# A change to a kernel

A Trainium2 kernel in raw Bass. Each change is traced through the code before it is run; then its result is given, and at the end why.

## The inputs

From the reference program:

~~~python
kernel_name = 'mk_seq_postln_d1_jaxref_r8_557d6e'
~~~

The reference program's inputs, by name, type and shape:

~~~text
L0_attn_x: float32 [8, 512, 128]
L0_attn_Wq: float32 [128, 128]
L0_attn_Wk: float32 [128, 64]
L0_attn_Wv: float32 [128, 64]
L0_attn_Wo: float32 [128, 128]
L0_attn_lambda_q1: float32 [4]
L0_attn_lambda_k1: float32 [4]
L0_attn_lambda_q2: float32 [4]
L0_attn_lambda_k2: float32 [4]
L0_attn_rms_w: float32 [8]
L0_ffn_router_w: float32 [128, 8]
L0_ffn_router_b: float32 [8]
L0_ffn_w1: float32 [8, 128, 1024]
L0_ffn_w2: float32 [8, 512, 128]
~~~

## The kernel

This version passes the check below. Parts that the changes do not touch are left out, as marked.

~~~python
import math
from contextlib import ExitStack
import numpy as np
import concourse.bass as bass
from concourse import mybir
F32 = mybir.dt.float32
BF16 = mybir.dt.bfloat16
U32 = mybir.dt.uint32
I32 = mybir.dt.int32
ALU = mybir.AluOpType
ACT = mybir.ActivationFunctionType
AX = mybir.AxisListType
B, T, E = 8, 512, 128
P = 128
H, KVH = 16, 8
HD = E // H // 2
NI = T // P
NX = 8
FFN = 512
NF = FFN // P
LAMBDA_INIT = 0.8 - 0.6 * math.exp(-0.3 * 12)
# ... lines 22 to 24 left out
Q_PART = [0, 0, 0, 1, 1, 2]
K_PART = [0, 1, 2, 0, 1, 0]
TERMS = len(Q_PART)
L = 64
NB = T // L
MROW = 2 * TERMS * HD
VW = 2 * HD + 1
SUPER = KVH // 2
NS = B * SUPER
CH = [0, 8, 1, 7, 2, 6, 3, 5, 4]
NC = len(CH)
NU = 2 * NC
# ... lines 37 to 43 left out
SLOT = 256
NSLOT = B * T // SLOT + NX - 1
NTILE = B * T // P
# ... lines 47 to 55 stand in the diff
        if slot == t and 0 <= g - lag < NS:
            found.append((name, g - lag))
    for slot, name, lag in BATCH_USES:
# ... lines 59 to 62 left out
def rings():
    nat, st, nat_out, st_out = {}, {}, 0, 0
    nat_at, st_at = [], []
# ... lines 66 to 74 stand in the diff
                    st_out += 1
                    st_at.append(st_out)
            for name, n in uses(g, t):
# ... lines 78 to 81 left out
                else:
                    st[name, n] = len(st_at)
                    st_out += 2 if name == "v" else 1
# ... lines 85 to 115 stand in the diff
        lam_s = sb("lam_s", [P, 4, HD])
        lam_p = sb("lam_p", [P, 2, HD])
        lam_d = sb("lam_d", [P, 4])
        lam_n = sb("lam_n", [P, 1])
        rms_s = sb("rms_s", [P, 1])
        rms_c = sb("rms_c", [P, 1])
        rw_s = sb("rw_s", [P, NX])
# ... lines 123 to 130 stand in the diff
        apart = sb("apart", [P, 2, 3, NB, 2, L], BF16)
        v_aug = sb("v_aug", [P, 2, KVH, NB, 32])
        qd = sb("qd", [P, KVH, T], BF16)
        kd = sb("kd", [P, KVH, T], BF16)
        qz = sb("qz", [P, KVH, NB, 2, L], BF16)
        kz = sb("kz", [P, KVH, NB, 2, L], BF16)
        mr = sb("mr", [P, 2, 2, NC, 2 * NB])
# ... lines 138 to 142 left out
        prob = work[:, :].rearrange("p (i r t) -> p i r t", i=NC, r=2)
# ... lines 144 to 156 left out
        xn = sb("xn", [P, NI, E])
# ... lines 158 to 191 left out
        bag2 = sb("bag2", [P, 2, SLOT // P, 2])
# ... lines 193 to 205 stand in the diff
        s_azero = sem("s_azero")
        s_mzero = sem("s_mzero")
        s_vzero = sem("s_vzero")
        s_lam = sem("s_lam")
# ... lines 210 to 216 stand in the diff
        s_stored = [sem("s_stored_q"), sem("s_stored_k")]
        s_vaug = sem("s_vaug")
        s_qz = [sem(f"s_qz{i}") for i in range(SUPER)]
        s_kz = [sem(f"s_kz{i}") for i in range(SUPER)]
        s_nat = sem("s_nat")
        s_nfree = sem("s_nfree")
# ... lines 223 to 226 left out
        s_st = sem("s_st")
        s_sfree = sem("s_sfree")
# ... lines 229 to 266 left out
        def wait(eng, s, n):
            if not isinstance(n, int) or n > 0:
                eng.wait_ge(s, n)
        def nat_wait(eng, no):
            if no >= NAT_RING:
                eng.wait_ge(s_nfree, NAT_OUT[no - NAT_RING])
        def st_wait(eng, no):
            if no >= ST_RING:
                eng.wait_ge(s_sfree, ST_OUT[no - ST_RING])
# ... lines 276 to 313 stand in the diff
                wait(sp, s_sfree, ST_OUT[ST_NO["turn_max", s]])
                sp.dma_start(max_rows[s].rearrange("v r q k j l -> (v r q k) (j l)"), mturn[:, :]).then_inc(s_mw, 16)
            def max_in(s):
                q = s % SUPER
                wait(sp, s_mw, 16 * (s + 1))
                for r in range(2):
                    for v in range(2):
                        sp.dma_start(qd[L * r + MROW:L * r + MROW + 6, 2 * q + v, :]
# ... lines 322 to 350 stand in the diff
                        load_apart(sp, qz, b, 0, q, r, s_qz[q])
                else:
                    wait(sp, s_written[1], STORED * (b + 1))
                    load_dense(sp, kd, b, 1, q, s_qz[q])
            def key_operands(s):
                b, q = s // SUPER, s % SUPER
                if s >= SUPER:
                    wait(sp, s_st, ST_NO["exp", s - SUPER, NU - 1] + 1)
                wait(sp, s_written[0], STORED * (b + 1))
                wait(sp, s_stored[1], STORED * (b + 1))
# ... lines 361 to 369 stand in the diff
                if 0 <= g - 1 < NS:
# ... lines 371 to 389 left out
                if b is not None and b + 1 < B:
                    wait(sp, s_nfree, NAT_OUT[NAT_NO["wo", b]])
                    sp.dma_start(xn[:, :, :], x[(b + 1) * T:(b + 2) * T, :].rearrange("(i p) d -> p i d", p=P))\
                        .then_inc(s_xn, 16)
# ... lines 394 to 399 left out
                sp.wait_ge(s_outs[par], 32 * ((NSLOT + 1 - par) // 2))
# ... lines 401 to 407 stand in the diff
                i, r = CH[u // 2], u % 2
                bk, lo = nat_bank(s, u), L * r
                if 0 < i < NB:
                    pe.matmul(bk[:, :].rearrange("p (n t) -> p n t", t=L)[:, NB - 1 - i:NB:i, :],
                              ident_h[lo:lo + L, :], mask_h[lo:lo + L, :], start=True, stop=True)
                else:
                    pe.matmul(bk[:, T - L:T], ident_h[lo:lo + L, :], mask_h[lo:lo + L, 0:L], start=True, stop=True)
            def nat_a(s, u):
                i, r = CH[u // 2], u % 2
# ... lines 417 to 431 stand in the diff
                if 0 < i < NB:
                    pe.matmul(bk[:, :].rearrange("p (n t) -> p n t", t=L)[:, 0:NB - i + 1:NB - i, :],
# ... lines 434 to 436 left out
            def st_a(s, u):
                i, r = CH[u // 2], 1 - u % 2
                bk, lo, kv, wa = st_bank(s, u), L * r, 2 * (s % SUPER), L * (NB - i)
# ... lines 440 to 443 left out
            def st_b_(s, u):
                i, r = CH[u // 2], 1 - u % 2
                bk, lo, kv, wa = st_bank(s, u), L * r, 2 * (s % SUPER) + 1, L * (NB - i)
                pe.matmul(bk[:, wa:T], kz[lo:lo + L, kv, NB - i].rearrange("p j l -> p (j l)"), qd[lo:lo + L, kv, wa:T],
                          start=False, stop=True, skip_group_check=True).then_inc(s_st, 1)
            def scores(g, u):
                i = CH[u // 2]
                has_nat, has_st = g < NS, 0 <= g - LAG < NS
# ... lines 452 to 465 stand in the diff
                    nat_a(g, u)
                if has_st and i < NB:
# ... lines 468 to 472 left out
            def pv(s, step):
                kv, vb = 2 * (s % SUPER), (s // SUPER) % 2
                of = STEPS[step]
                wait(pe, s_sfree, ST_OUT[ST_NO["exp", s, 2 * max(of) + 1]])
                if step == 0:
                    wait(pe, s_ot, s)
                    if s % SUPER == 0 and s:
                        wait(pe, s_sfree, ST_OUT[ST_NO["v", s // SUPER]])
                for v in range(2):
                    pos = of[v]
                    kb = CH[pos] if v == 0 else NB - CH[pos]
                    for r in range(2):
                        t = 2 * v + r
                        cols = prob[:, pos, r, 0:T - L * kb] if v == 0 else prob[:, pos, r, L * kb:T]
# ... lines 487 to 495 stand in the diff
                                  xt_s[:, n, :, :].rearrange("p j l -> p (j l)"), wv_s[:, :], start=True, stop=True)
                return m
# ... lines 498 to 504 stand in the diff
                    bk, done = st_b[no % ST_RING], s_st
                    st_wait(pe, no)
                if name == "turn_max":
                    wait(pe, s_msp, 4 * (n + 1))
# ... lines 509 to 514 stand in the diff
                elif name == "turn_attn":
                    wait(pe, s_post, 4 * n + 4)
                    for i in range(NI):
# ... lines 518 to 523 stand in the diff
                                      start=True, stop=True)
                elif name == "turn_x1":
# ... lines 526 to 528 left out
                elif name == "router":
                    wait(pe, s_sfree, ST_OUT[ST_NO["turn_x1", n]])
                    for i in range(NI):
                        m = pe.matmul(bk[:, i * NX:(i + 1) * NX], x1t[:, i * P:(i + 1) * P], rw_s[:, :],
                                      start=True, stop=True)
# ... lines 534 to 553 stand in the diff
                        scores(g, u)
# ... lines 555 to 600 left out
            slots(pe, slot)
# ... lines 602 to 610 stand in the diff
                wait(act, s_st, no + 1)
# ... lines 612 to 618 stand in the diff
                                         src[L * j:L * j + L, :].rearrange("p (n k v) -> p k n v", k=KVH, v=2 * HD),
                                         ACT.Copy).then_inc(done, 1)
            def take(name, n):
                if name in FOR_DVE:
                    return
                no = ST_NO[name, n]
                bk = st_b[no % ST_RING]
# ... lines 626 to 630 left out
                if name == "turn_max":
                    wait(act, s_mw, 16 * n)
                    dst, src = mturn[:, :], bk[0:96, 0:P // 2].bitcast(BF16)
                elif name == "turn_ot":
                    q = n % SUPER
                    if q == 0 and n:
                        wait(act, s_post, 4 * (n // SUPER - 1) + 1)
                    dst = on_s[:, :, 2 * q:2 * q + 2, :, :].rearrange("p i k r c -> p i (k r) c")
# ... lines 639 to 644 stand in the diff
            def take_ot(s):
# ... lines 646 to 660 stand in the diff
                for t in range(NC):
# ... lines 662 to 671 left out
            def normalise(j, k, n):
                wait(act, s_rs2, 3 * (j + 1))
                wait(act, s_outs[n % 2], 32 * (2 * k + n // 2))
                for a in range(SLOT // P):
                    nc.scalar.activation(ynorm[:, n % 2, a, :], ymix[:, n % 2, a, :], ACT.Identity,
                                         bias=shift2[:, n % 2, a:a + 1],
                                         scale=rstd2[:, n % 2, a:a + 1]).then_inc(s_norm, 1)
            def slot(j, k, n):
                for f in range(NF):
                    wait(act, s_h, NF * j + f + 1)
                    wait(act, s_u, NF * (j - 1) + f + 1)
                    nc.scalar.activation(sa[:, f, :], banks[f][:, 0:SLOT], ACT.Silu).then_inc(s_silu, 1)
# ... lines 684 to 687 left out
                normalise(j, j // RING, j % RING)
# ... lines 689 to 717 stand in the diff
                wait(pool, s_mt, 2 * (s + 1))
                if s:
                    wait(pool, s_sfree, ST_OUT[ST_NO["turn_max", s - 1]])
                nc.gpsimd.tensor_copy(msplit[:, :, 0], src).then_inc(s_msp, 1)
                wait(pool, s_msp, n + 1)
                nc.gpsimd.tensor_tensor(mrest[:, :], src, msplit[:, :, 0], ALU.subtract).then_inc(s_msp, 1)
# ... lines 724 to 764 left out
            def layer_norm(b):
# ... lines 766 to 768 left out
                nc.gpsimd.tensor_scalar(vare[:, :], bag[:, :, 1], LN_EPS, None, ALU.add).then_inc(s_rstd, 1)
# ... lines 770 to 772 left out
                for i in range(NI):
# ... lines 774 to 789 stand in the diff
                            over_total(b)
# ... lines 791 to 838 left out
        def _(dve):
# ... lines 840 to 882 stand in the diff
                wait(dve, s_newton, n)
                V.tensor_reduce(ss[:, :], sq[:, :, :], AX.X, ALU.add).then_inc(s_ss, 1)
                wait(dve, s_ss, 2 * b + 1)
                V.tensor_scalar(ss[:, :], ss[:, :], 2 * HD * RMS_EPS, None, ALU.add).then_inc(s_ss, 1)
                wait(dve, s_ss, 2 * b + 2)
                V.tensor_scalar(nv[:, :], ss[:, :], -0.5, None, ALU.mult).then_inc(s_newton, 1)
                V.tensor_scalar(nint[:, :], ss[:, :].bitcast(I32), 1, None, ALU.logical_shift_right)\
                    .then_inc(s_newton, 1)
# ... lines 891 to 906 stand in the diff
            def take(name, n):
# ... lines 908 to 914 stand in the diff
                    wait(dve, s_x1, 4 * n)
                    V.tensor_tensor(res[:, :, :], bk[:, :].rearrange("p (i d) -> p i d", i=NI), xn[:, :, :],
                                    ALU.add).then_inc(s_nfree, 1)
                    wait(dve, s_nfree, NAT_OUT[no])
# ... lines 919 to 924 left out
                elif name == "router":
                    V.tensor_tensor(logit[:, NI * n:NI * n + NI, :],
# ... lines 927 to 951 stand in the diff
                        V.reciprocal(rl[:, :], on_s[:, :, :, :, :].rearrange("p i k r (j v) -> p (i k r j) v", v=VW)
                                     [:, :, 2 * HD]).then_inc(s_rl, 1)
                        wait(dve, s_rl, 2 * b + 1)
                        second = rl[:, :].rearrange("p (n j) -> p n j", j=2)[:, :, 1]
                        V.tensor_scalar(second, second, lam_n[:, 0:1], None, ALU.mult).then_inc(s_rl, 1)
# ... lines 957 to 1052 left out
def kernel(L0_attn_x, L0_attn_Wq, L0_attn_Wk, L0_attn_Wv, L0_attn_Wo, L0_attn_lambda_q1, L0_attn_lambda_k1,
           L0_attn_lambda_q2, L0_attn_lambda_k2, L0_attn_rms_w, L0_ffn_router_w, L0_ffn_router_b, L0_ffn_w1,
           L0_ffn_w2):
    import ml_dtypes
    import concourse.bacc as bacc
# ... lines 1058 to 1064 stand in the diff
    k_swap = ((kv * 2 + j) * HD + (d ^ 2)).ravel()
# ... lines 1066 to 1076 stand in the diff
    iota = np.concatenate([np.broadcast_to(iota, (P, iota.size)), np.arange(P, dtype=f)[:, None], rows], 1)
    pad = np.zeros((NSLOT * SLOT, XW), f)
    pad[:, E + 1] = B * T + np.arange(NSLOT * SLOT)
# ... lines 1080 to 1089 stand in the diff
        "lam": np.concatenate([np.asarray(a) for a in (L0_attn_lambda_q1, L0_attn_lambda_k1, L0_attn_lambda_q2,
                                                       L0_attn_lambda_k2)]),
        "rms": np.tile(np.asarray(L0_attn_rms_w), H)[:, None],
# ... lines 1093 to 1102 stand in the diff
    nc = bacc.Bacc("TRN2", target_bir_lowering=False, num_devices=1)
    args = [nc.dram_tensor(k, v.shape, mybir.dt.from_np(v.dtype), kind="ExternalInput").ap()
            for k, v in arrays.items()]
    args.append(nc.dram_tensor("out_dram", (B * T + NSLOT * SLOT, E), F32, kind="ExternalOutput").ap())
# ... lines 1107 to 1109 left out
~~~

## The check

Each version is built for the chip and then run in the instruction-level simulator with its race detector on. The run must end, and the outputs must be finite and agree with the reference within bounds. A version can fail by a data race, a semaphore race, a deadlock, NaN or inf, wrong values, a read of memory that it has not written, or a refusal by the build. The simulator fills memory that was never written with NaN and refuses most reads of bytes that still belong to an earlier tile.

## Change 1, to the kernel above

~~~diff
--- before.py
+++ after.py
@@ -47,9 +47,9 @@
 RING = 4
 XW = E + 2
 PAIR_USES = [(2, "turn_max", 1), (4, "turn_ot", 3)]
-BATCH_USES = [(6, "q", -4), (8, "q_swap", -4), (6, "k", -3), (8, "k_swap", -3), (2, "v", -1),
-              (6, "turn_attn", 10), (8, "wo", 10), (6, "turn_x1", 11), (8, "router", 11)]
-FOR_DVE = ("q", "q_swap", "k", "k_swap", "wo", "router")
+BATCH_USES = [(6, "q", -4), (6, "k", -3), (2, "v", -1), (6, "turn_attn", 10), (8, "wo", 10), (6, "turn_x1", 11),
+              (8, "router", 11)]
+FOR_DVE = ("wo", "router")
 def uses(g, t):
     found = []
     for slot, name, lag in PAIR_USES:
@@ -66,9 +66,10 @@
     for g in range(PHASES):
         for t in range(NC):
             if g < NS:
-                nat["max", g, t] = len(nat_at)
-                nat_out += 1
-                nat_at.append(nat_out)
+                for u in (2 * t, 2 * t + 1):
+                    nat["max", g, u] = len(nat_at)
+                    nat_out += 1
+                    nat_at.append(nat_out)
             if 0 <= g - LAG < NS:
                 for u in (2 * t, 2 * t + 1):
                     st["exp", g - LAG, u] = len(st_at)
@@ -85,31 +86,28 @@
                     st_at.append(st_out)
     return nat, st, nat_at, st_at
 NAT_NO, ST_NO, NAT_OUT, ST_OUT = rings()
-NAT_RING, ST_RING = 2, 3
-def build(nc, xT, x, wq, wv, wo, lam, rms, router_w, router_b, w12, c_rope, c_ident, c_mask, c_tri, c_iota,
-          c_spare, c_pad, out):
+NAT_RING, ST_RING = 4, 3
+def build(nc, xT, x, wq, wv, wo, lam, rms, router_w, router_b, w12, c_rope, c_sign, c_ident, c_mask, c_tri, c_iota,
+          c_minus, c_pad, out):
     with ExitStack() as ctx:
         def sb(name, shape, dt=F32):
             return ctx.enter_context(nc.sbuf_tensor(name, shape, dt))
         def bank(name, width=512):
             return ctx.enter_context(nc.psum_tensor(name, [P, width], F32))
-        def two_banks(name):
-            return ctx.enter_context(nc.psum_tensor(name, [P, 2, 512], F32))
         def sem(name):
             return ctx.enter_context(nc.semaphore(name))
-        qk_parts = nc.dram_tensor("qk_parts", (B, 2, TERMS, 2, 2, HD, KVH, T), BF16).ap()
-        qk_apart = nc.dram_tensor("qk_apart", (B, 2, TERMS, 2, 2, HD, KVH, 2 * T), BF16).ap()
+        qk_parts = nc.dram_tensor("qk_parts", (B, 2, TERMS, 4, 2, HD // 2, KVH, T), BF16).ap()
+        qk_apart = nc.dram_tensor("qk_apart", (B, 2, TERMS, 4, 2, HD // 2, KVH, 2 * T), BF16).ap()
         max_rows = nc.dram_tensor("max_rows", (NS, 2, 2, NB, 3, 2, L), BF16).ap()
         x_sorted = nc.dram_tensor("x_sorted", (NSLOT * SLOT, XW), F32).ap()
         rope = sb("rope", [P, 4, T])
         ident = sb("ident", [P, P])
-        ident_b = sb("ident_b", [P, P], BF16)
-        ident_h = sb("ident_h", [P, P], BF16)
-        mask_h = sb("mask_h", [P, 2 * L], BF16)
-        turned_h = sb("turned_h", [P, 2 * L], BF16)
+        bits = sb("bits", [P, 4, P], BF16)
+        ident_b, ident_h, mask_h, turned_h = (bits[:, i, :] for i in range(4))
         tri = sb("tri", [P, 2, P])
         iota = sb("iota", [P, 16 + NSLOT + NX + 1 + NTILE])
         wq_s = sb("wq_s", [P, 4, P])
+        sign = sb("sign", [P, 2, P])
         wv_s = sb("wv_s", [P, KVH * 2 * HD])
         wo_s = sb("wo_s", [P, P])
         wo_n = sb("wo_n", [P, P])
@@ -123,8 +121,7 @@
         rb_s = sb("rb_s", [P, NX])
         half = sb("half", [P, NI])
         xt_s = sb("xt_s", [P, NB, 2, L])
-        rot1 = sb("rot1", [P, 2, T])
-        rot2 = sb("rot2", [P, 2, T])
+        xr = sb("xr", [P, 4, T])
         rot = sb("rot", [P, 2, T])
         rest = sb("rest", [P, 2, T])
         parts = sb("parts", [P, 2, 3, T], BF16)
@@ -193,13 +190,16 @@
         var2 = sb("var2", [P, 2, SLOT // P])
         rstd2 = sb("rstd2", [P, 2, SLOT // P])
         shift2 = sb("shift2", [P, 2, SLOT // P])
-        nat_b = [two_banks(f"nat{i}") for i in range(NAT_RING)]
-        banks = [nat_b[i // 2][:, i % 2, :] for i in range(4)] + [bank(f"bank{i}") for i in range(4, 8)]
-        st_b, pv_b = banks[4:7], banks[7]
-        s_w = sem("s_w")
+        banks = [bank(f"bank{i}") for i in range(8)]
+        nat_b, st_b, pv_b = banks[0:4], banks[4:7], banks[7]
+        s_wq = sem("s_wq")
+        s_wv = sem("s_wv")
+        s_bits = sem("s_bits")
+        s_sign = sem("s_sign")
         s_rope = sem("s_rope")
         s_const = sem("s_const")
-        s_spare = sem("s_spare")
+        s_minus = sem("s_minus")
+        s_clear = sem("s_clear")
         s_xt = sem("s_xt")
         s_xn = sem("s_xn")
         s_half = sem("s_half")
@@ -210,7 +210,7 @@
         s_lexp = sem("s_lexp")
         s_won = sem("s_won")
         s_first = sem("s_first")
-        s_turned = [sem("s_turned_q"), sem("s_turned_k")]
+        s_xr = sem("s_xr")
         s_split = [sem("s_split_q"), sem("s_split_k")]
         s_written = [sem("s_written_q"), sem("s_written_k")]
         s_apart = [sem("s_apart_q"), sem("s_apart_k")]
@@ -276,38 +276,33 @@
         def batch_of(g, lag):
             b = (g - lag) // SUPER
             return b if (g - lag) % SUPER == 0 and 0 <= b < B else None
-        consts = [(ident[:, :], c_ident), (ident_b[:, :], c_mask[:, 0:P]), (wo_s[:, :], wo),
-                  (tri[:, :, :], c_tri), (iota[:, :], c_iota),
-                  (lam_s[:, :, :].rearrange("p a d -> p (a d)"), lam.partition_broadcast(P)),
-                  (rw_s[:, :], router_w), (rms_s[:, :], rms), (rb_s[:, :], router_b.partition_broadcast(P))]
+        consts = [(ident[:, :], c_ident), (wo_s[:, :], wo),
+                  (lam_s[:, :, :].rearrange("p a d -> p (a d)"), lam.partition_broadcast(P)), (rms_s[:, :], rms),
+                  (rw_s[:, :], router_w), (rb_s[:, :], router_b.partition_broadcast(P)),
+                  (tri[:, :, :], c_tri), (iota[:, :], c_iota)]
         ALL_CONST = 16 * len(consts)
         def write_parts(eng, bn, a):
-            wait(eng, s_split[a], 5 * bn + 5)
+            wait(eng, s_split[a], 4 * bn + 4)
             for term, part in enumerate((Q_PART, K_PART)[a]):
-                eng.dma_start(qk_parts[bn, a, term].rearrange("j r d k t -> (j r d k) t"),
+                eng.dma_start(qk_parts[bn, a, term].rearrange("g r d k t -> (g r d k) t"),
                               parts[:, a, part, :]).then_inc(s_written[a], 16)
         def write_apart(eng, bn, a):
             wait(eng, s_apart[a], 2 * bn + 2)
             for term, part in enumerate((Q_PART, K_PART)[a]):
-                eng.dma_start(qk_apart[bn, a, term].rearrange("j r d k t -> (j r d k) t"),
+                eng.dma_start(qk_apart[bn, a, term].rearrange("g r d k t -> (g r d k) t"),
                               apart[:, a, part, :, :, :].rearrange("p n j l -> p (n j l)"))\
                     .then_inc(s_stored[a], 16)
         def load_dense(eng, dst, bn, a, q, done):
             for r in range(2):
                 eng.dma_start(dst[L * r:L * r + MROW, 2 * q:2 * q + 2, :].rearrange("p k t -> p (k t)"),
                               qk_parts[bn, a, :, :, r, :, 2 * q:2 * q + 2, :]
-                              .rearrange("m j d k t -> (m j) d (k t)")).then_inc(done, 16)
+                              .rearrange("m g d k t -> (m g) d (k t)")).then_inc(done, 16)
         def load_apart(eng, dst, bn, a, q, r, done):
             eng.dma_start(dst[L * r:L * r + MROW, 2 * q:2 * q + 2, :, :, :].rearrange("p k n j l -> p (k n j l)"),
                           qk_apart[bn, a, :, :, r, :, 2 * q:2 * q + 2, :]
-                          .rearrange("m j d k t -> (m j) d (k t)")).then_inc(done, 16)
+                          .rearrange("m g d k t -> (m g) d (k t)")).then_inc(done, 16)
         STORED = 16 * TERMS
         LOADED = 16 * 4
-        spare = [(dst[L * r + MROW:L * r + L], n) for dst, n in ((qz[:, :, :, :, :].rearrange("p k n j l -> p (k n j l)"), 0),
-                                                                 (kd[:, :, :].rearrange("p k t -> p (k t)"), 0),
-                                                                 (kz[:, :, :, :, :].rearrange("p k n j l -> p (k n j l)"), 1),
-                                                                 (qd[:, :, :].rearrange("p k t -> p (k t)"), 0))
-                 for r in range(2)]
         @block.sync
         def _(sp):
             def max_out(s):
@@ -322,29 +317,11 @@
                                      .rearrange("p (q l) -> p q l", l=L),
                                      max_rows[s, v, r].rearrange("q k j l -> (k j) q l")).then_inc(s_mrow[q], 16)
             sp.dma_start(xt_s[:, :, :, :], xT[:, 0]).then_inc(s_xt, 16)
-            sp.dma_start(wq_s[:, :, :], wq).then_inc(s_w, 16)
-            sp.dma_start(wv_s[:, :], wv).then_inc(s_w, 16)
-            sp.dma_start(ident_h[:, :], c_mask[:, P:2 * P]).then_inc(s_w, 16)
-            sp.dma_start(mask_h[:, :], c_mask[:, 2 * P:3 * P]).then_inc(s_w, 16)
-            sp.dma_start(turned_h[:, :], c_mask[:, 3 * P:4 * P]).then_inc(s_w, 16)
-            for dst, src in consts:
-                sp.dma_start(dst, src).then_inc(s_const, 16)
-            sp.dma_start(xn[:, :, :], x[0:T, :].rearrange("(i p) d -> p i d", p=P)).then_inc(s_xn, 16)
-            write_apart(sp, 0, 0)
-            write_parts(sp, 0, 1)
-            write_parts(sp, 0, 0)
-            write_apart(sp, 0, 1)
-            wait(sp, s_stored[0], STORED)
-            for r in range(2):
-                load_apart(sp, qz, 0, 0, 0, r, s_qz[0])
-            wait(sp, s_written[1], STORED)
-            load_dense(sp, kd, 0, 1, 0, s_qz[0])
-            wait(sp, s_first, 5)
-            sp.dma_start(xt_s[:, :, :, :], xT[:, 1]).then_inc(s_xt, 16)
+            sp.dma_start(bits[:, :, :], c_mask).then_inc(s_bits, 16)
             def row_operands(s, dst):
                 b, q = s // SUPER, s % SUPER
                 if s >= SUPER:
-                    wait(sp, s_nat, NAT_NO["max", s - SUPER, NC - 1] + 1)
+                    wait(sp, s_nat, NAT_NO["max", s - SUPER, NU - 1] + 1)
                 if dst is qz:
                     wait(sp, s_stored[0], STORED * (b + 1))
                     for r in range(2):
@@ -361,9 +338,19 @@
                 load_dense(sp, qd, b, 0, q, s_kz[q])
                 for r in range(2):
                     load_apart(sp, kz, b, 1, q, r, s_kz[q])
+            write_apart(sp, 0, 0)
+            row_operands(0, qz)
+            write_parts(sp, 0, 0)
+            write_apart(sp, 0, 1)
             row_operands(1, qz)
             row_operands(1, kd)
+            sp.wait_ge(s_clear, 4)
+            for r in range(2):
+                sp.dma_start(kz[L * r + MROW:L * r + MROW + 6, :, :, :, :].rearrange("p k n j l -> p (k n j l)"),
+                             c_minus).then_inc(s_minus, 16)
             key_operands(0)
+            wait(sp, s_first, 3)
+            sp.dma_start(xt_s[:, :, :, :], xT[:, 1]).then_inc(s_xt, 16)
             for g in range(PHASES):
                 if g == 0:
                     sp.dma_start(x_sorted, c_pad).then_inc(s_xzero, 16)
@@ -401,7 +388,7 @@
         @block.tensor
         def _(pe):
             def nat_bank(s, u):
-                return nat_b[NAT_NO["max", s, u // 2] % NAT_RING][:, u % 2, :]
+                return nat_b[NAT_NO["max", s, u] % NAT_RING]
             def st_bank(s, u):
                 return st_b[ST_NO["exp", s, u] % ST_RING]
             def nat_mask(s, u):
@@ -417,15 +404,14 @@
                 bk, lo, kv, wa = nat_bank(s, u), L * r, 2 * (s % SUPER), L * (NB - i)
                 m = pe.matmul(bk[:, 0:wa], qz[lo:lo + L, kv, NB - 1 - i].rearrange("p j l -> p (j l)"),
                               kd[lo:lo + L, kv, 0:wa], start=False, stop=True, skip_group_check=True)
-                if i == 0 and u % 2:
+                if i == 0:
                     m.then_inc(s_nat, 1)
             def nat_b_(s, u):
                 i, r = CH[u // 2], u % 2
                 bk, lo, kv, wa = nat_bank(s, u), L * r, 2 * (s % SUPER) + 1, L * (NB - i)
-                m = pe.matmul(bk[:, wa:T], qz[lo:lo + L, kv, i - 1].rearrange("p j l -> p (j l)"),
-                              kd[lo:lo + L, kv, 0:T - wa], start=False, stop=True, skip_group_check=True)
-                if u % 2:
-                    m.then_inc(s_nat, 1)
+                pe.matmul(bk[:, wa:T], qz[lo:lo + L, kv, i - 1].rearrange("p j l -> p (j l)"),
+                          kd[lo:lo + L, kv, 0:T - wa], start=False, stop=True, skip_group_check=True)\
+                    .then_inc(s_nat, 1)
             def st_mask(s, u):
                 i, r = CH[u // 2], 1 - u % 2
                 bk, lo = st_bank(s, u), L * r
@@ -452,14 +438,14 @@
                 if has_nat:
                     if u == 0:
                         wait(pe, s_qz[g % SUPER], LOADED * (g // SUPER + 1))
-                    if u % 2 == 0:
-                        nat_wait(pe, NAT_NO["max", g, u // 2])
+                    nat_wait(pe, NAT_NO["max", g, u])
                     nat_mask(g, u)
                 if has_st:
                     s = g - LAG
                     if u == 0:
                         wait(pe, s_kz[s % SUPER], LOADED * (s // SUPER + 1))
                         wait(pe, s_mrow[s % SUPER], LOADED * (s // SUPER + 1))
+                        wait(pe, s_minus, 32)
                     st_wait(pe, ST_NO["exp", s, u])
                     st_mask(s, u)
                 if has_nat and i < NB:
@@ -487,9 +473,15 @@
                         m = pe.matmul(pv_b[32 * t:32 * t + 32, L * kb:T], v_aug[:, vb, kv + v, kb, :], cols,
                                       start=kb == 0, stop=True, skip_group_check=True)
                 m.then_inc(s_pv, 1)
-            def project(name, bk):
-                k = ["q", "q_swap", "k", "k_swap"].index(name)
-                return pe.matmul(bk[:, :], wq_s[:, k, :], xt_s[:, :, 0, :], start=True, stop=True)
+            def project(a, bk):
+                for c in range(4):
+                    lo, f = 32 * c, c % 2
+                    pe.matmul(bk[lo:lo + 32, :], wq_s[:, 2 * a, lo:lo + 32], xr[:, 2 * f, :], start=True, stop=False)
+                for c in range(4):
+                    lo, f = 32 * c, c % 2
+                    m = pe.matmul(bk[lo:lo + 32, :], wq_s[:, 2 * a + 1, lo:lo + 32], xr[:, 2 * f + 1, :], start=False,
+                                  stop=True)
+                return m
             def project_v(bk):
                 for n in range(NB):
                     m = pe.matmul(bk[:, L * n:L * n + L],
@@ -498,7 +490,7 @@
             def use(name, n):
                 if name in FOR_DVE:
                     no = NAT_NO[name, n]
-                    bk, done = nat_b[no % NAT_RING][:, 0, :], s_nat
+                    bk, done = nat_b[no % NAT_RING], s_nat
                     nat_wait(pe, no)
                 else:
                     no = ST_NO[name, n]
@@ -509,6 +501,7 @@
                     m = pe.transpose(bk[0:96, 0:P // 2].bitcast(BF16),
                                      msplit[:, :, :].rearrange("p c k -> p (c k)"), ident_b[:, :])
                 elif name == "turn_ot":
+                    wait(pe, s_const, ALL_CONST)
                     wait(pe, s_ot, n + 1)
                     for i in range(NI):
                         m = pe.transpose(bk[:, i * P:(i + 1) * P], ot[:, i * P:(i + 1) * P], ident[:, :])
@@ -518,6 +511,7 @@
                         m = pe.transpose(bk[:, i * P:(i + 1) * P],
                                          dn[:, 16 * i:16 * i + 16, :].rearrange("p n v -> p (n v)"), ident[:, :])
                 elif name == "wo":
+                    wait(pe, s_won, 1)
                     wait(pe, s_sfree, ST_OUT[ST_NO["turn_attn", n]])
                     for i in range(NI):
                         m = pe.matmul(bk[:, i * P:(i + 1) * P], dt_s[:, i * P:(i + 1) * P], wo_n[:, :],
@@ -534,20 +528,21 @@
                 elif name == "v":
                     m = project_v(bk)
                 else:
-                    wait(pe, s_xt, 16 * (n + 1))
-                    m = project(name, bk)
+                    wait(pe, s_xr, 4 * (n + 1))
+                    m = project(0 if name == "q" else 1, bk)
                 m.then_inc(done, 1)
-            pe.wait_ge(s_xt, 16)
-            pe.wait_ge(s_w, 80)
-            for n, name in enumerate(["q", "q_swap", "k", "k_swap"]):
-                project(name, banks[n]).then_inc(s_first, 1)
+            pe.wait_ge(s_wq, 16)
+            pe.wait_ge(s_sign, 2 + 16)
+            pe.wait_ge(s_xr, 4)
+            project(0, banks[0]).then_inc(s_first, 1)
+            project(1, banks[1]).then_inc(s_first, 1)
+            pe.wait_ge(s_wv, 16)
             project_v(banks[4]).then_inc(s_first, 1)
-            pe.wait_ge(s_const, ALL_CONST)
-            pe.wait_ge(s_spare, 16 * len(spare))
-            pe.wait_ge(s_won, 1)
+            pe.wait_ge(s_bits, 16)
+            pe.wait_ge(s_clear, 4)
             pe.wait_ge(s_vaug, 2)
             for a in range(2):
-                pe.wait_ge(s_turned[a], 2)
+                pe.wait_ge(s_split[a], 2)
             for g in range(PHASES):
                 for t in range(NC):
                     for u in (2 * t, 2 * t + 1):
@@ -602,9 +597,10 @@
             down(NSLOT - 1, (NSLOT - 1) % RING)
         @block.scalar
         def _(act):
+            nc.scalar.dma_start(wq_s[:, :, :], wq).then_inc(s_wq, 16)
+            nc.scalar.dma_start(sign[:, :, :], c_sign).then_inc(s_sign, 16)
             nc.scalar.dma_start(rope[:, :, :], c_rope).then_inc(s_rope, 16)
-            for dst, n in spare:
-                nc.scalar.dma_start(dst, c_spare[n, :, 0:dst.shape[1]]).then_inc(s_spare, 16)
+            nc.scalar.dma_start(wv_s[:, :], wv).then_inc(s_wv, 16)
             def exp(s, u):
                 pos, r = u // 2, 1 - u % 2
                 no = ST_NO["exp", s, u]
@@ -612,7 +608,8 @@
                 if s:
                     step = max(n for n in range(NPV) if pos in STEPS[n])
                     wait(act, s_pv, NPV * (s - 1) + step + 1)
-                nc.scalar.activation(prob[:, pos, r, :], st_b[no % ST_RING][:, :], ACT.Exp).then_inc(s_sfree, 1)
+                nc.scalar.activation(prob[:, pos, r, :], st_b[no % ST_RING][:, :], ACT.Exp,
+                                     scale=HD ** -0.5).then_inc(s_sfree, 1)
             def take_v(src, bn, done):
                 for j in range(2):
                     nc.scalar.activation(v_aug[L * j:L * j + L, bn % 2, :, :, VW * j:VW * j + 2 * HD],
@@ -639,6 +636,10 @@
                     src = bk[:, :].rearrange("p (i t c) -> p i t c", i=NI, t=4)[:, :, :, 0:2 * VW]
                 elif name == "turn_attn":
                     dst, src = dt_s[:, :], bk[:, :]
+                elif name in ("q", "k"):
+                    a = 0 if name == "q" else 1
+                    wait(act, s_split[a], 4 * n)
+                    dst, src = rot[:, a, :], bk[:, :]
                 else:
                     dst, src = x1t[:, :], bk[:, :]
                 nc.scalar.activation(dst, src, ACT.Copy).then_inc(s_sfree, 1)
@@ -646,15 +647,24 @@
                 wait(act, s_pv, NPV * (s + 1))
                 nc.scalar.activation(ot[:, :], pv_b[:, :], ACT.Copy).then_inc(s_ot, 1)
             def part(a, k):
-                wait(act, s_split[a], 2 * k + 1)
-                nc.scalar.activation(parts[:, a, k, :], (rot, rest)[k][:, a, :], ACT.Copy).then_inc(s_split[a], 1)
-            act.wait_ge(s_first, 5)
-            act.wait_ge(s_vzero, 3)
+                if k == 0:
+                    wait(act, s_first, a + 1)
+                wait(act, s_split[a], 2 * k)
+                nc.scalar.activation(parts[:, a, k, :], (banks[a][:, :], rest[:, a, :])[k], ACT.Copy)\
+                    .then_inc(s_split[a], 1)
             part(0, 0)
             part(0, 1)
             part(1, 0)
             part(1, 1)
+            write_parts(nc.scalar, 0, 1)
+            act.wait_ge(s_first, 3)
+            act.wait_ge(s_vzero, 3)
             take_v(banks[4], 0, s_vaug)
+            act.wait_ge(s_written[1], STORED)
+            load_dense(nc.scalar, kd, 0, 1, 0, s_qz[0])
+            for dst, src in consts:
+                nc.scalar.dma_start(dst, src).then_inc(s_const, 16)
+            nc.scalar.dma_start(xn[:, :, :], x[0:T, :].rearrange("(i p) d -> p i d", p=P)).then_inc(s_xn, 16)
             act.wait_ge(s_lam, 2)
             nc.scalar.activation(lam_d[:, 2:4], lam_d[:, 0:2], ACT.Exp).then_inc(s_lexp, 1)
             for g in range(PHASES):
@@ -689,29 +699,43 @@
         @block.gpsimd
         def _(pool):
             pool.memset(half[:, :], -0.5).then_inc(s_half, 1)
+            pool.memset(kd[:, :, :].rearrange("p k t -> p (k t)").bitcast(F32), 0.0).then_inc(s_clear, 1)
             pool.memset(v_aug[:, :, :, :, :].rearrange("p b k n v -> p (b k n v)"), 0.0).then_inc(s_vzero, 1)
             for j in range(2):
                 pool.wait_ge(s_vzero, j + 1)
                 pool.memset(v_aug[L * j:L * j + L, :, :, :, VW * j + 2 * HD:VW * j + VW]
                             .rearrange("p b k n v -> p (b k n) v"), 1.0).then_inc(s_vzero, 1)
+            def turn(bn, i):
+                wait(pool, s_xt, 16 * (bn + 1))
+                if i == 0 and bn > 1:
+                    wait(pool, s_st, ST_NO["k", bn - 1] + 1)
+                nc.gpsimd.tensor_tensor(xr[:, i, :].rearrange("p (n l) -> p n l", l=L), xt_s[:, :, 0, :],
+                                        rope[:, i, :].rearrange("p (n l) -> p n l", l=L), ALU.mult).then_inc(s_xr, 1)
             def split(bn, a, k):
+                wait(pool, s_split[a], 4 * bn + k)
                 if k == 0:
-                    wait(pool, s_turned[a], 2 * bn + 2)
-                wait(pool, s_split[a], 5 * bn + k)
-                if bn and k in (1, 3, 4):
+                    wait(pool, s_sfree, ST_OUT[ST_NO["qk"[a], bn]])
+                if k != 1:
                     wait(pool, s_written[a], STORED * bn)
                     wait(pool, s_apart[a], 2 * bn)
                 if k == 0:
-                    m = nc.gpsimd.tensor_tensor(rot[:, a, :], rot1[:, a, :], rot2[:, a, :], ALU.add)
+                    m = nc.gpsimd.tensor_copy(parts[:, a, 0, :], rot[:, a, :])
                 elif k == 1:
-                    m = nc.gpsimd.tensor_copy(parts[:, a, 0, :], rot[:, a, :])
+                    m = nc.gpsimd.tensor_tensor(rest[:, a, :], rot[:, a, :], parts[:, a, 0, :], ALU.subtract)
                 elif k == 2:
-                    m = nc.gpsimd.tensor_tensor(rest[:, a, :], rot[:, a, :], parts[:, a, 0, :], ALU.subtract)
-                elif k == 3:
                     m = nc.gpsimd.tensor_copy(parts[:, a, 1, :], rest[:, a, :])
                 else:
                     m = nc.gpsimd.tensor_tensor(parts[:, a, 2, :], rest[:, a, :], parts[:, a, 1, :], ALU.subtract)
                 m.then_inc(s_split[a], 1)
+            def set_apart(bn, a):
+                wait(pool, s_split[a], 4 * bn + 4)
+                wait(pool, s_stored[a], STORED * bn)
+                for j in range(2):
+                    wait(pool, s_apart[a], 2 * bn + j)
+                    nc.gpsimd.tensor_copy(apart[L * j:L * j + L, a, :, :, j, :].rearrange("p k n l -> p (k n) l"),
+                                          parts[L * j:L * j + L, a, :, :].rearrange("p k (n l) -> p (k n) l", l=L))\
+                        .then_inc(s_apart[a], 1)
+                pool.wait_ge(s_apart[a], 2 * bn + 2)
             def split_max(s):
                 src = mt[:, s % 2, :, :, :].rearrange("p v r q -> p (v r q)")
                 n = 4 * s
@@ -774,16 +798,21 @@
                     nc.gpsimd.tensor_scalar(x1_all[:, NI * b + i, 0:E], res[:, i, :], bag[:, i, 0:1], rstd[:, i:i + 1],
                                             ALU.subtract, ALU.mult).then_inc(s_x1, 1)
             pool.wait_ge(s_vzero, 3)
-            for k in (0, 2, 4):
-                split(0, 1, k)
+            pool.memset(kz[:, :, :, :, :].rearrange("p k n j l -> p (k n j l)").bitcast(F32), 0.0).then_inc(s_clear, 1)
+            pool.memset(qd[:, :, :].rearrange("p k t -> p (k t)").bitcast(F32), 0.0).then_inc(s_clear, 1)
             for g in range(PHASES):
                 for t in range(NC):
                     if t == 0 and 0 <= g - 1 < NS:
                         split_max(g - 1)
                     for a in range(2):
                         b = batch_of(g, a - 3)
-                        if b and t < 5:
+                        if b and t < 4:
                             split(b, a, t)
+                        if b and t == 4:
+                            set_apart(b, a)
+                    b = batch_of(g, -4)
+                    if b and 1 <= t < 5:
+                        turn(b, t - 1)
                     b = batch_of(g, 6)
                     if b is not None:
                         if t == 6:
@@ -840,43 +869,47 @@
             V = nc.vector
             V.memset(apart[:, :, :, :, :, :].rearrange("p a k n j l -> p (a k n j l)").bitcast(F32), 0.0)\
                 .then_inc(s_azero, 1)
+            V.memset(qz[:, :, :, :, :].rearrange("p k n j l -> p (k n j l)").bitcast(F32), 0.0).then_inc(s_clear, 1)
             V.memset(mr[:, :, :, :, :].rearrange("p a r i n -> p (a r i n)"), -BIG).then_inc(s_mzero, 1)
-            def rotate(name, bn, src):
-                k = ["q", "q_swap", "k", "k_swap"].index(name)
-                wait(dve, s_split[k // 2], 5 * bn - 4)
-                return V.tensor_tensor((rot1, rot2)[k % 2][:, k // 2, :], src[:, :], rope[:, k, :], ALU.mult)
-            def set_apart(bn, a):
-                wait(dve, s_split[a], 5 * bn + 5)
-                wait(dve, s_stored[a], STORED * bn)
+            def first_apart(a):
+                wait(dve, s_split[a], 4)
                 for j in range(2):
                     V.tensor_copy(apart[L * j:L * j + L, a, :, :, j, :].rearrange("p k n l -> p (k n) l"),
                                   parts[L * j:L * j + L, a, :, :].rearrange("p k (n l) -> p (k n) l", l=L))\
                         .then_inc(s_apart[a], 1)
+            def first_rest(a, k):
+                wait(dve, s_split[a], 2 * k + 1)
+                src, dst = ((banks[a][:, :], rest[:, a, :]), (rest[:, a, :], parts[:, a, 2, :]))[k]
+                V.tensor_tensor(dst, src, parts[:, a, k, :], ALU.subtract).then_inc(s_split[a], 1)
+            dve.wait_ge(s_sign, 16)
+            dve.wait_ge(s_wq, 16)
+            for a in range(2):
+                V.tensor_tensor(wq_s[:, 2 * a + 1, :], wq_s[:, 2 * a + 1, :], sign[:, 0, :], ALU.mult)\
+                    .then_inc(s_sign, 1)
             dve.wait_ge(s_rope, 16)
-            for n, name in enumerate(["q", "q_swap", "k", "k_swap"]):
-                wait(dve, s_first, n + 1)
-                rotate(name, 0, banks[n]).then_inc(s_turned[n // 2], 1)
-                if n == 1:
-                    wait(dve, s_turned[0], 2)
-                    V.tensor_tensor(rot[:, 0, :], rot1[:, 0, :], rot2[:, 0, :], ALU.add).then_inc(s_split[0], 1)
-            wait(dve, s_split[0], 2)
-            V.tensor_tensor(rest[:, 0, :], rot[:, 0, :], parts[:, 0, 0, :], ALU.subtract).then_inc(s_split[0], 1)
-            wait(dve, s_split[0], 4)
-            V.tensor_tensor(parts[:, 0, 2, :], rest[:, 0, :], parts[:, 0, 1, :], ALU.subtract).then_inc(s_split[0], 1)
+            dve.wait_ge(s_xt, 16)
+            for i in range(4):
+                V.tensor_tensor(xr[:, i, :].rearrange("p (n l) -> p n l", l=L), xt_s[:, :, 0, :],
+                                rope[:, i, :].rearrange("p (n l) -> p n l", l=L), ALU.mult).then_inc(s_xr, 1)
             wait(dve, s_azero, 1)
-            set_apart(0, 0)
-            set_apart(0, 1)
-            dve.wait_ge(s_const, ALL_CONST)
-            V.tensor_tensor(lam_p[:, :, :], lam_s[:, 0:4:2, :], lam_s[:, 1:4:2, :], ALU.mult).then_inc(s_lam, 1)
-            dve.wait_ge(s_lam, 1)
-            V.tensor_reduce(lam_d[:, 0:2], lam_p[:, :, :], AX.X, ALU.add).then_inc(s_lam, 1)
-            dve.wait_ge(s_lexp, 1)
-            V.tensor_scalar(lam_n[:, :], lam_d[:, 3:4], lam_d[:, 2:3], -LAMBDA_INIT, ALU.subtract, ALU.add)\
-                .then_inc(s_lam, 1)
-            V.tensor_scalar(rms_c[:, :], rms_s[:, :], (1.0 - LAMBDA_INIT) * math.sqrt(2 * HD), None, ALU.mult)\
-                .then_inc(s_lam, 1)
-            dve.wait_ge(s_lam, 4)
-            V.tensor_scalar(wo_n[:, :], wo_s[:, :], rms_c[:, 0:1], None, ALU.mult).then_inc(s_won, 1)
+            first_rest(0, 0)
+            first_rest(0, 1)
+            first_rest(1, 0)
+            first_apart(0)
+            first_rest(1, 1)
+            first_apart(1)
+            def head_constants():
+                dve.wait_ge(s_const, ALL_CONST)
+                V.tensor_tensor(lam_p[:, :, :], lam_s[:, 0:4:2, :], lam_s[:, 1:4:2, :], ALU.mult).then_inc(s_lam, 1)
+                dve.wait_ge(s_lam, 1)
+                V.tensor_reduce(lam_d[:, 0:2], lam_p[:, :, :], AX.X, ALU.add).then_inc(s_lam, 1)
+                dve.wait_ge(s_lexp, 1)
+                V.tensor_scalar(lam_n[:, :], lam_d[:, 3:4], lam_d[:, 2:3], -LAMBDA_INIT, ALU.subtract, ALU.add)\
+                    .then_inc(s_lam, 1)
+                V.tensor_scalar(rms_c[:, :], rms_s[:, :], (1.0 - LAMBDA_INIT) * math.sqrt(2 * HD), None, ALU.mult)\
+                    .then_inc(s_lam, 1)
+                dve.wait_ge(s_lam, 4)
+                V.tensor_scalar(wo_n[:, :], wo_s[:, :], rms_c[:, 0:1], None, ALU.mult).then_inc(s_won, 1)
             def first_guess(b):
                 n = NEWTON * b
                 wait(dve, s_post, 4 * b + 3)
@@ -891,16 +924,16 @@
                 wait(dve, s_newton, n + 2)
                 V.tensor_scalar(rinv[:, :].bitcast(I32), nint[:, :], -1.0, float(0x5F3759DF), ALU.mult, ALU.add)\
                     .then_inc(s_newton, 1)
-            def row_max(s, t):
-                no, i = NAT_NO["max", s, t], CH[t]
-                if t == 0:
+            def row_max(s, u):
+                no, i = NAT_NO["max", s, u], CH[u // 2]
+                if u < 2:
                     wait(dve, s_mt, 2 * (s - 1))
                 wait(dve, s_nat, no + 1)
-                V.tensor_reduce(mr[:, s % 2, :, i, i:i + NB],
-                                nat_b[no % NAT_RING][:, :, :].rearrange("p r (n t) -> p r n t", t=L), AX.X, ALU.max)\
+                V.tensor_reduce(mr[:, s % 2, u % 2, i, i:i + NB],
+                                nat_b[no % NAT_RING][:, :].rearrange("p (n t) -> p n t", t=L), AX.X, ALU.max)\
                     .then_inc(s_nfree, 1)
             def pair_max(s):
-                wait(dve, s_nfree, NAT_OUT[NAT_NO["max", s, NC - 1]])
+                wait(dve, s_nfree, NAT_OUT[NAT_NO["max", s, NU - 1]])
                 wait(dve, s_msp, 4 * (s - 2) + 2)
                 V.tensor_reduce(mt[:, s % 2, 0, :, ::-1], mr[:, s % 2, :, 0:NB, 0:NB], AX.X, ALU.max).then_inc(s_mt, 1)
                 V.tensor_reduce(mt[:, s % 2, 1, :, :], mr[:, s % 2, :, 1:NC, NB:2 * NB], AX.X, ALU.max).then_inc(s_mt, 1)
@@ -908,7 +941,7 @@
                 if name not in FOR_DVE:
                     return
                 no = NAT_NO[name, n]
-                bk = nat_b[no % NAT_RING][:, 0, :]
+                bk = nat_b[no % NAT_RING]
                 wait(dve, s_nat, no + 1)
                 if name == "wo":
                     wait(dve, s_xn, 16 * (n + 1))
@@ -927,25 +960,18 @@
                                     bk[:, 0:NI * NX].rearrange("p (i e) -> p i e", i=NI),
                                     rb_s[:, :].unsqueeze(1).to_broadcast([P, NI, NX]), ALU.add)\
                         .then_inc(s_nfree, 1)
-                else:
-                    rotate(name, n, bk).then_inc(s_nfree, 1)
-                    a = 0 if name in ("q", "q_swap") else 1
-                    if name in ("q_swap", "k_swap"):
-                        wait(dve, s_nfree, NAT_OUT[no])
-                        dve.nop(nofuse=True).then_inc(s_turned[a], 2)
             wait(dve, s_mzero, 1)
             for g in range(PHASES):
                 for t in range(NC):
                     if g < NS:
-                        row_max(g, t)
+                        row_max(g, 2 * t)
+                        row_max(g, 2 * t + 1)
                     for name, n in uses(g, t):
                         take(name, n)
                     if g < NS and t == NC - 1:
                         pair_max(g)
-                    for a in range(2):
-                        b = batch_of(g, a - 3)
-                        if b and t == 7:
-                            set_apart(b, a)
+                    if g == 0 and t == NC - 1:
+                        head_constants()
                     b = batch_of(g, 6)
                     if b is not None and t == 6:
                         wait(dve, s_sfree, ST_OUT[ST_NO["turn_ot", SUPER * b + SUPER - 1]])
@@ -1058,7 +1084,8 @@
     from concourse.bass_utils import run_bass_kernel_spmd
     f = np.float32
     x = np.ascontiguousarray(L0_attn_x).reshape(B * T, E)
-    j, r, d, kv = np.meshgrid(range(2), range(2), range(HD), range(KVH), indexing="ij")
+    j, f2, r, d2, kv = np.meshgrid(range(2), range(2), range(2), range(HD // 2), range(KVH), indexing="ij")
+    d = 2 * d2 + f2
     q_col = (((2 * kv + r) * 2 + j) * HD + d).ravel()
     q_swap = (((2 * kv + r) * 2 + j) * HD + (d ^ 2)).ravel()
     k_col = ((kv * 2 + j) * HD + d).ravel()
@@ -1066,11 +1093,9 @@
     Wq, Wk, w2 = np.asarray(L0_attn_Wq), np.asarray(L0_attn_Wk), np.asarray(L0_ffn_w2)
     inv_freq = 1.0 / 10000.0 ** (np.arange(0, HD, 2, dtype=f) / HD)
     freqs = np.outer(np.arange(T, dtype=f), inv_freq)
-    dd = d.ravel()
-    cos = np.cos(freqs).astype(f).T[dd % 2]
-    sin = np.sin(freqs).astype(f).T[dd % 2] * np.where(dd < 2, 1, -1)[:, None]
-    scale = HD ** -0.5
-    rope = np.stack([cos * scale, sin * scale, cos, sin], 1).astype(f)
+    cos, sin = np.cos(freqs).astype(f).T, np.sin(freqs).astype(f).T
+    rope = np.stack([cos[0], sin[0], cos[1], sin[1]])
+    sign = np.where(d.ravel() < 2, 1, -1)[None, None, :]
     before = (np.arange(P)[:, None] < np.arange(P)[None, :]).astype(f)
     iota = np.concatenate([np.arange(16) * SLOT, np.arange(NSLOT), np.arange(NX)]).astype(f)
     rows = np.arange(B * T, dtype=f).reshape(NTILE, P).T
@@ -1080,10 +1105,9 @@
     row = np.arange(P) % L
     apart = (row[:, None] == row[None, :]).astype(f)
     causal = np.where(row[None, :] > row[:, None], MASKED, 0.0)
-    spare = np.zeros((2, L - MROW, KVH, NB, 2, L))
+    minus = np.zeros((3, 2, KVH, NB, 2, L))
     for j in range(2):
-        spare[1, j:6:2, :, :, j] = -1
-    spare = spare.reshape(2, L - MROW, KVH * NB * 2 * L)
+        minus[:, j, :, :, j] = -1
     arrays = {
         "xT": x.T.reshape(P, B, NB, 1, L).repeat(2, 3), "x": x, "wq": np.stack([Wq[:, q_col], Wq[:, q_swap], Wk[:, k_col], Wk[:, k_swap]], 1),
         "wv": np.asarray(L0_attn_Wv), "wo": np.asarray(L0_attn_Wo),
@@ -1093,10 +1117,10 @@
         "router_w": np.asarray(L0_ffn_router_w), "router_b": np.asarray(L0_ffn_router_b),
         "w12": np.concatenate([np.asarray(L0_ffn_w1), w2.reshape(NX, NF, P, E).transpose(0, 2, 1, 3)
                                .reshape(NX, P, NF * E)], 2).reshape(NX * P, 3 * FFN),
-        "c_rope": rope, "c_ident": np.eye(P, dtype=f),
-        "c_mask": np.concatenate([np.eye(P), apart, causal, causal.T], 1).astype(ml_dtypes.bfloat16),
+        "c_rope": np.broadcast_to(rope, (P,) + rope.shape), "c_sign": np.broadcast_to(sign, (P, 2, P)).astype(f), "c_ident": np.eye(P, dtype=f),
+        "c_mask": np.concatenate([np.eye(P), apart, causal, causal.T], 1).astype(ml_dtypes.bfloat16).reshape(P, 4, P),
         "c_tri": np.stack([before, np.ones((P, P), f)], 1), "c_iota": iota,
-        "c_spare": spare.astype(ml_dtypes.bfloat16),
+        "c_minus": minus.reshape(6, KVH * NB * 2 * L).astype(ml_dtypes.bfloat16),
         "c_pad": pad,
     }
     arrays = {"in_" + k: np.ascontiguousarray(v) for k, v in arrays.items()}
~~~

### Trace

1. The hunks, in order.
   - Tables: `q_swap`/`k_swap` go, and q/k move to the ST ring.
   - `rings`: one nat entry per u.
   - Allocation: `NAT_RING` 4, single banks; new `bits`, `sign`, `xr`; new semaphores `s_wq`, `s_wv`, `s_bits`, `s_sign`, `s_minus`, `s_clear`, `s_xr`.
   - DMA helpers: four groups g, two d; the `spare` DMAs are gone.
   - SP: new prologue with a `c_minus` load into `kz`.
   - PE: nat increments per u, `project` by 32-column quadrants, new prologue waits.
   - ACT: issues start loads and `write_parts(0,1)`, adds an exp scale, takes q/k.
   - Pool: memsets of `kd`, `kz`, `qd`; `turn`, a four-step `split`, and `set_apart`.
   - DVE: memset of `qz`, `first_rest`, `first_apart`, late `head_constants`, `row_max` per u.
   - Host: column order, rope, sign, `minus`.

2. Rotation values. Columns run (j, f2, r, d2, kv), so each c = 2j+f2 covers 2·2·8 = 32 columns. `rope` is [cos0, sin0, cos1, sin1], and `xr[:, 2*f]` with `xr[:, 2*f+1]` picks the pair for f = c%2 = d%2. The sign by d<2 multiplies the swap weights. The result equals q·cos ± q_swap·sin, as before. HD is 4; the old 0.5 on q becomes `scale=HD ** -0.5` on the exponent. The maximum is also subtracted unscaled, so the two agree.

3. Quadrant matmuls. Do eight matmuls in one bank clear one another? For c = 0..3 `start=True` lands on partitions 32c to 32c+31, then the `start=False` matmuls follow. The Trainium skill's PSUM page gives the zero region as bank × quadrant, so each start clears only its own strip. 128×32 weights by 512 columns fit one bank.

4. Row layout. `MROW` is 48. In `load_dense`, m·g·d = 6·4·2 = 48; m's stride is 4 times g's, so `(m g)` merges. q and k use one order. j is the outermost half of the partitions, so `apart`'s halves at L*j still hold j.

5. `s_split`, batch 0: ACT `part(a,0)` makes 1, DVE `first_rest(a,0)` 2, ACT 3, DVE 4. Each waits for the previous count. PE waits for 2 before reusing banks 0 and 1, after both PSUM readers. Bank 4 is covered by `s_vaug` 2. Batch 1: ACT writes `rot` after count 4, Pool splits after `ST_OUT` of q, and counts run 5 to 8. The last batch, 7, runs 29 to 32 the same way.

6. `xr` reuse. Batch 1: Pool `turn(1,0)` waits `s_xt` 32, which SP issues after `s_first` 3; both first projections have read `xr` by then. Batch 2 waits for the k matmul of batch 1. PE's q use waits `s_xr` 8 for batch 1. PE reads `xt_s` for v after that wait, so v's completion also follows Pool's reads. The left-out SP lines that load later `xT` batches do not decide this.

7. Ring slots. Slot 6 carries q at g≡0, k at 1, turn_attn at 2, turn_x1 at 3 (mod 4), with no clash. Nat: 18 entries a phase, ring 4; PE increments `s_nat` once per u (`i == 0` in nat_a, otherwise nat_b_), DVE frees one per u. CH 0 and CH 8 each give one increment, and the counts agree.

8. Deadlock through `head_constants`? ACT waits `s_lam` 2 before its phases, while DVE gives it at g=0, t=8. PE phase 0 has no exp and its q entry has number 0, so `st_wait` passes. DVE's row maxima need PE only. The constants were issued by ACT earlier. DVE's wait for `s_lexp` follows `s_lam` 2. It closes.

9. Semaphore totals. `s_sign`: 16 from DMA, then two from DVE issued after its wait for 16; PE waits 18. `s_clear`: `kd`, `qz`, `kz`, `qd`, total 4, and the waits ask for 4. `s_qz[0]` gets 32 from SP and 32 from ACT, and `LOADED` is 64.

10. Clears against loads. Previously no memset touched `qz`, `kd`, `kz` or `qd`: the `spare` DMAs wrote only rows MROW to L, disjoint from the rows that `load_dense` and `load_apart` write. Now each memset covers whole tensors. For `qz`: DVE memsets it before `first_apart(0)`, and SP loads only after `s_apart[0]` reaches 2. The skill's PSUM page calls VectorE's queue strict FIFO, so that count follows the memset. For `kz` and `qd`: `sp.wait_ge(s_clear, 4)` stands before `c_minus` and `key_operands(0)`.

11. `kd`. Pool writes all of it: `pool.memset(kd[...], 0.0).then_inc(s_clear, 1)`. The first load is ACT's `load_dense(nc.scalar, kd, 0, 1, 0, s_qz[0])`, after `act.wait_ge(s_vzero, 3)`; Pool's v_aug memsets follow the kd memset on each core, so this load is ordered.

12. The second load is SP's `row_operands(1, kd)`. With s=1 the `s >= SUPER` wait is skipped; it waits `s_written[1]` 96, then writes kd[0:48, 2:4] and kd[64:112, 2:4]. Does any earlier SP wait carry Pool's memset?
   - `s_apart[0]`, `s_apart[1]`: DVE. Its waits to that point are `s_sign`, `s_wq`, `s_rope`, `s_xt`, `s_azero`, `s_split`, none of them from Pool.
   - `s_split[0]` 4: ACT and DVE.
   - `s_stored[0]`: SP's own DMAs.
   - `s_written[1]`: ACT's DMAs, issued by `write_parts(nc.scalar, 0, 1)`, which stands before `act.wait_ge(s_vzero, 3)`. ACT had waited only for `s_first` and `s_split`.
   - `s_first` 1 and 2: PE after `s_wq`, `s_sign`, `s_xr`, before its `s_clear` wait.
   
   No Pool increment is in the chain, and `sp.wait_ge(s_clear, 4)` comes one call after the kd load. The memset and the DMA write the same bytes with nothing between them. In time the memset will probably finish long before, so values would probably be right, but no semaphore says so.

13. Other moved waits: `turn_ot` waits `ALL_CONST` before `ident`, `wo` waits `s_won`, and the masks wait `s_bits`; these close.

14. Forecast: arithmetic, rings and progress hold. The unordered write pair on `kd`, Pool memset against SP's pair-1 load, exists on every schedule, and a race detector that follows semaphore order should report it first.

Verdict before the run: it fails with a data race (chance of passing: 14 in 100).

### Result

The version failed with a data race.

~~~text
RaceCondition: Single-core race (core 0)
WRITE(kd) without proper synchronization with prior op WRITE(kd) which is Pool instruction #6, but this WRITE is only synchronized with Pool instructions through #4. The current op is SDMA packets on HWDGE queue of SP (qSPDynamicHW) engines 0,1,2,3,4,5,6,7,8,9,10,11 (#24 on engine 0).
Prior Instruction I-10498 :  PL Memset out=[dt.float32@kd_set:[[2048, 128], [1, 2048]]] mode=Const constant=0  update:S[s_clear]++1
Current Instruction I-82 :  SP DMACopy wait:S[s_written_k]>=96 out=[dt.bfloat16@kd_set+1024:[[4096, 48], [1, 1], [1, 1024]]] in=[dt.bfloat16@qk_parts_set+394240:[[16384, 24], [4096, 2], [1, 1024]]] queue=qSPDynamicHW mode=Copy oob_is_err=True cce_op=AluOpType.bypass single_packet=False ant_dge_precooked=False  update:S[s_qz1]+=16
Prior Instruction Traceback:
  File 
~~~

## Trying a fix

Step 12 found this: I-10498, Pool's `kd` memset (#6), against I-82, SP's pair-1 `kd` load (`s_qz1`), which waits only for `s_written_k` at 96 and knows Pool through #4. The existing `s_clear` wait belongs before that load; steps 10 and 11 clear its siblings.

~~~diff
--- before.py
+++ after.py
@@ -344,6 +344,6 @@
             write_apart(sp, 0, 1)
             row_operands(1, qz)
+            sp.wait_ge(s_clear, 4)
             row_operands(1, kd)
-            sp.wait_ge(s_clear, 4)
             for r in range(2):
                 sp.dma_start(kz[L * r + MROW:L * r + MROW + 6, :, :, :, :].rearrange("p k n j l -> p (k n j l)"),
~~~

All four clears now precede the pair-1 `kd` load, and `c_minus` and `key_operands(0)` still follow the wait. No count or allocation changes. Pool's last two memsets wait only for its own `s_vzero`, and the `qz` clear stands early on DVE, so SP cannot close a cycle. The remaining risk is a second fault behind the first, likely around left-out readers of the constants or the reshuffled start. Chance of passing: 82 in 100.

The patched version passed the check.

The run confirms that the missing order on `kd` was the only fault this check reports; it does not test the patched version on a chip. The patch cures the fault by moving one line. It orders slightly more than needed: the pair-1 load now also waits for the `kz` and `qd` clears, whose bytes it does not write. The `qz` clear was before it already, by step 10. No part of the change is lost.

## Why change 1 failed

Two writes to the same bytes from different issuers need a semaphore path from the first to the second; that rule comes from the race message. Before the change the `spare` DMAs filled only rows `MROW` to `L` of each half, disjoint from the rows that `load_dense` and `load_apart` write, so those loads needed no order against the fill. The `kd` memset covers the loaded rows as well, and for SP's pair-1 load that path was missing.

On a chip (not run), the Trainium skill's overview calls unsynchronised access by parallel engines a real hazard. A late memset would zero loaded keys, but the long DMA chain probably hides it, so harm is unclear.

The trace in hindsight. The forecast was right, by the real cause. Step 12 decided it: it followed each SP wait before the second `kd` load, found no Pool increment, and named kd[0:48, 2:4]. Recounted: 24 merged rows times 2 is 48; `s_split` runs 5 to 8 for batch 1 and 29 to 32 for batch 7; `s_clear` totals 4. Step 8's "PE phase 0 has no exp" rests on `LAG`, whose value is left out. Step 6 left the later `xT` loads open. Step 7's "18 entries a phase" counts only the row maxima: a phase with `wo` or `router` has one nat entry more, which the tables number as well, so the ring still holds. The patched version keeps the rotation, the rings and the late `head_constants`, so its pass settles those doubts for the simulator only.

To carry over. When a fill grows to cover bytes that loads write too, as when a partial fill by DMA becomes a memset of the whole tensor, trace from every later load into that tensor, on each issuing queue, back to the memset's increment or to one ordered after the memset, as `s_vzero` is for the first `kd` load; a wait placed after one of the loads does not cover it.
